# A change to a kernel

A Trainium2 kernel in raw Bass. Each change is traced through the code before it is run; then its result is given, and at the end why.

## The inputs

The reference program's inputs, by name, type and shape:

~~~text
x: float32 [128, 64, 256]
cond_256: float32 [128, 64]
L0_cond_weight: float32 [256]
L0_cond_bias: float32 [256]
L0_cond_lin_w: float32 [256, 64]
L0_cond_lin_b: float32 [256]
L1_cond_attn_gamma_w: float32 [256, 64]
L1_cond_attn_beta_w: float32 [256, 64]
L1_cond_W_q: float32 [256, 256]
L1_cond_W_k: float32 [256, 256]
L1_cond_W_v: float32 [256, 256]
L1_cond_W_o: float32 [256, 256]
L1_cond_attn_alpha_w: float32 [256, 64]
L1_cond_ffn_gamma_w: float32 [256, 64]
L1_cond_ffn_beta_w: float32 [256, 64]
L1_cond_gate_w: float32 [1024, 256]
L1_cond_hidden_w: float32 [1024, 256]
L1_cond_out_w: float32 [256, 1024]
L1_cond_out_b: float32 [256]
L1_cond_ffn_alpha_w: float32 [256, 64]
~~~

## The kernel

This version passes the check below. Parts that the changes do not touch are left out, as marked.

~~~python
from contextlib import ExitStack
import concourse.bass as bass
from concourse import mybir
ALU = mybir.AluOpType
ACT = mybir.ActivationFunctionType
F32 = mybir.dt.float32
F32R = mybir.dt.float32r
AX_X = mybir.AxisListType.X
P = 128
BATCH, SEQ, D = 128, 64, 256
HEADS, DH, HID, COND = 16, 16, 1024, 64
TOKENS = BATCH * SEQ
KT = D // P
HT = HID // P
BLK = 512
TILES = BLK // P
NBLK = TOKENS // BLK
PART = BLK // 2
PSEQ = PART // SEQ
NPART = 2 * NBLK
HALF = P // 2
NC = 4
VW = 2 * DH
SCALE = (HEADS / D) ** 0.5
ROOT_D = D ** -0.5
LN_EPS, RMS_EPS = 1e-5, 1e-6
SHIFT, A_GAMMA, A_BETA, A_ALPHA, F_GAMMA, F_BETA, F_ALPHA = range(7)
WQ, WK, WV, WO = range(4)
LN_W, LN_B, LIN_B, OUT_B = range(4)
RES = 5
FFN_AT = 12
FIRST_SLOT = -8
FFN_STEPS = 4 * NPART
LAST_SLOT = FFN_AT + FFN_STEPS + 2
SPLITS = {-4: (0, 2), -3: (4,), -2: (6,), 1: (5,), 3: (7,), 6: (8,), 9: (1,), 11: (3,), 12: (9,), 13: (10,), 14: (11,)}
SPLIT_ORDER = [c for chunks in SPLITS.values() for c in chunks]
OUT_W_AT = -3
QUAD = 32
def conditioned_block(nc, x, cond_t, mod_w, feat_vecs, attn_w, gate_w, hidden_w, out_w, identity, head_mask, out_t):
    with ExitStack() as ctx:
        def sb(name, shape, dt=F32):
            return ctx.enter_context(nc.sbuf_tensor(name, shape, dt))
        def sem(name):
            return ctx.enter_context(nc.semaphore(name))
        psum = ctx.enter_context(nc.psum_tensor("psum", [P, 8, BLK], F32))
        bank = [psum[:, i] for i in range(8)]
        gate_bank, hidden_bank, y_bank = bank[0], bank[1], bank[2]
        norm_bank, work = bank[1], bank[7]
        score_bank = bank[3:7]
        scores = [psum[:, 3:7, 2 * i * P:(2 * i + 1) * P].rearrange("p r (a k) -> p r a k", k=SEQ) for i in range(2)]
        attended_t = psum[:, 3:7, P:2 * P].rearrange("p s (h t) -> p h s t", h=2)
        mod = sb("mod", [P, 7, KT, BATCH])
        vecs = sb("vecs", [P, 4, KT])
        w_sq = sb("w_sq", [P, KT])
# ... lines 55 to 63 left out
        ffn_hi = sb("ffn_hi", [P, 3, KT * HID], F32R)
        ffn_lo = sb("ffn_lo", [P, 3, KT * HID], F32R)
# ... lines 66 to 95 left out
        tanh = sb("tanh", [P, BLK])
        late = sb("late", [P, 4 * BLK])
        prod_hi = [sb(f"prod_hi{i}", [P, BLK], F32R) for i in range(2)]
        prod_lo = [sb(f"prod_lo{i}", [P, BLK], F32R) for i in range(2)]
        gated_f = late[:, 0:KT * PART].rearrange("p (k c) -> p k c", k=KT)
        prod, act_gate = late[:, 2 * BLK:3 * BLK], late[:, 3 * BLK:4 * BLK]
# ... lines 102 to 130 left out
        gate_mm, tanh_made, act_made, hidden_mm = sem("gate_mm"), sem("tanh_made"), sem("act_made"), sem("hidden_mm")
        prod_made, prod_hi_made, prod_lo_made = sem("prod_made"), sem("prod_hi_made"), sem("prod_lo_made")
        out_mm, gated_f_made, y_made = sem("out_mm"), sem("gated_f_made"), sem("y_made")
        last_gated, last_made = sem("last_gated"), sem("last_made")
        block = ctx.enter_context(nc.Block())
        def is_part(m):
            return 0 <= m < NPART
        def is_seq(g):
            return 0 <= g < BATCH
        def is_step(f):
            return 0 <= f < FFN_STEPS
        def wide(g):
            return g < FFN_AT
        def turn_bank(g):
            return gate_bank if g % 2 else y_bank if wide(g) else work
        def early_out(m):
            return PSEQ * (m + 1) + 3 < FFN_AT
        def out_bank(m):
            return norm_bank if early_out(m) else work
        def is_group(grp):
            return is_part(grp + 2) or is_part(grp - 2)
        def norm_step(s):
            return 3 if s in (-2, -1) else s % PSEQ
        def split_no(c):
            return SPLIT_ORDER.index(c) + 1
        def norm_cols(grp, n):
            return slice(0 if is_part(grp + 2) else 2 * n, 4 * n if is_part(grp - 2) else 2 * n)
        def part_mod(row, m):
            return mod[:, row, :, m * PSEQ:(m + 1) * PSEQ].unsqueeze(3).broadcast_to([P, KT, PSEQ, SEQ])
        def kt_mod(row, kt, m):
            return mod[:, row, kt, m * PSEQ:(m + 1) * PSEQ].unsqueeze(2).broadcast_to([P, PSEQ, SEQ])
        def by_seq(ap):
            return ap.rearrange("p (s t) -> p s t", t=SEQ)
        def kt_by_seq(ap):
            return ap.rearrange("p k (s t) -> p k s t", t=SEQ)
        def res_part(m):
            return x_res[:, m // 2 % RES, :, m % 2 * PART:(m % 2 + 1) * PART]
        def proj_bank(w, m):
            return y_bank if m == 0 and w in (WQ, WV) else work
        def by_kt(ap):
            return ap.rearrange("p (k c) -> p k c", k=KT)
        def mod_bank(i, width):
            return bank[(0, 2, 3, 4)[i // 4]][:, i % 4 * P:i % 4 * P + width]
        def split_cols(w, i):
            return w[:, i].rearrange("p k d -> p (k d)")
        def raw_weight(i):
            return w_raw[:, i * KT * D:(i + 1) * KT * D]
        def ffn_cols(w, c):
            return w[:].rearrange("p w c -> p (w c)")[:, c * BLK:(c + 1) * BLK]
        def raw_cols(c):
            return ffn_raw[c // 4][:, c % 4 * BLK:(c % 4 + 1) * BLK]
        @block.sync
        def _(sp):
            def load_x(b):
                sp.dma_start(xin[b % 2][:], x[b * BLK:(b + 1) * BLK, :].rearrange("(t p) d -> p t d", p=P)
                             ).then_inc(x_loaded[b % 2], 16)
            def load_half(i):
                sp.dma_start(xin[0][:, 2 * i:2 * i + 2], x[i * PART:(i + 1) * PART, :].rearrange("(t p) d -> p t d", p=P)
                             ).then_inc(half_loaded if i == 0 else x_loaded[0], 16)
            def load_mod(first, last, signal):
                sp.dma_start(mod_stage[:, first * D:last * D].rearrange("p (w d) -> p w d", d=D),
                             mod_w[first:last].rearrange("w c d -> c w d")).then_inc(signal, 16)
            def store(m):
                sp.wait_ge(y_made, m + 1)
                sp.dma_start(out_t.rearrange("(k p) c -> p k c", p=P)[:, :, m * PART:(m + 1) * PART], res_part(m)
                             ).then_inc(stored[m // 2 % RES], 16)
            sp.dma_start(cond_sb[0:COND, 0:BATCH], cond_t).then_inc(mod_loaded, 16)
            load_mod(SHIFT, A_BETA, mod_loaded)
            load_half(0)
            sp.dma_start(ident[:], identity).then_inc(loaded, 16)
            sp.dma_start(vecs[:], feat_vecs).then_inc(loaded, 16)
            sp.dma_start(mask[:], head_mask).then_inc(loaded, 16)
            load_half(1)
            load_mod(A_BETA, F_ALPHA + 1, rest_loaded)
            sp.dma_start(w_raw[:].rearrange("p (w k d) -> p w k d", w=4, k=KT),
                         attn_w.rearrange("w (k p) d -> p w k d", p=P)).then_inc(attn_loaded, 16)
            load_x(1)
            for i, w in enumerate((gate_w, hidden_w)):
                sp.dma_start(ffn_raw[i].rearrange("p (k h) -> p k h", k=KT),
                             w.rearrange("(k p) h -> p k h", p=P)).then_inc(ffn_loaded, 16)
            for s in range(FIRST_SLOT, LAST_SLOT):
                if s == OUT_W_AT:
                    sp.wait_ge(w_lo_made, 4)
                    sp.dma_start(ffn_raw[2].rearrange("p (t d) -> p t d", t=HT),
                                 out_w.rearrange("(t p) d -> p t d", p=P)).then_inc(out_w_loaded, 16)
                if (s + 4) % (2 * PSEQ) == 0 and (s + 4) // (2 * PSEQ) + 2 < NBLK:
                    sp.wait_ge(x_turned, (s + 4) // PSEQ + 2)
                    load_x((s + 4) // (2 * PSEQ) + 2)
                m = (s - FFN_AT - PSEQ - 1) // PSEQ
                if (s - FFN_AT - 1) % PSEQ == 0 and 0 <= m < NPART - 1:
                    store(m)
            for kt in range(KT):
                sp.wait_ge(last_made, kt + 1)
                sp.dma_start(out_t[kt * P:(kt + 1) * P, TOKENS - PART:TOKENS], res_part(NPART - 1)[:, kt]
                             ).then_inc(stored[(NBLK - 1) % RES], 16)
            for i in range(RES):
                sp.wait_ge(stored[i], 16 * (KT * len(range(i, NBLK, RES)) + (i == (NBLK - 1) % RES)))
        @block.tensor
        def _(pe):
            def three_pass(out, stat_hi, stat_lo, mov_hi, mov_lo, first, last):
                pe.matmul(out, stat_hi, mov_hi, start=first, stop=False)
                pe.matmul(out, stat_hi, mov_lo, start=False, stop=False)
                return pe.matmul(out, stat_lo, mov_hi, start=False, stop=last)
            def modulation(first, rows):
                for i in range(first * KT, (first + rows) * KT):
                    row, kt = i // KT, i % KT
                    mm = pe.matmul(mod_bank(i, P), mod_stage[:, row * D + kt * P:row * D + (kt + 1) * P],
                                   cond_sb[0:COND, 0:BATCH], start=True, stop=True)
                mm.then_inc(mod_mm, 1)
            def norm_bank_read(j, grp):
                if j == 0 and is_part(grp + 2):
                    pe.wait_ge(res_made, 2 * (grp + 2) + 2)
                if j == 1 and is_group(grp):
                    pe.wait_ge(ms_read, grp + 3)
                if j == 2 and is_part(grp + 2):
                    pe.wait_ge(scaled_a, grp + 3)
                if j == 2 and is_part(grp - 2):
                    pe.wait_ge(scaled_f, grp - 1)
            def norm_bank_free(s):
                norm_bank_read(2 if s in (4, 8) else norm_step(s - 1), (s - 1) // PSEQ)
                if s % PSEQ == 0 and s >= 2 * PSEQ and early_out(s // PSEQ - 2):
                    pe.wait_ge(gated_a_made, s // PSEQ - 1)
                if s - FFN_AT >= 1:
                    pe.wait_ge(prod_made, min(s - FFN_AT, FFN_STEPS))
            def turn_x(m):
                pe.wait_ge(x_normed, m + 1)
                for i in range(2):
                    for kt in range(KT):
                        mm = pe.transpose(norm_bank[:, kt * PART + i * P:kt * PART + (i + 1) * P],
                                          xin[m // 2 % 2][:, m % 2 * 2 + i, kt * P:(kt + 1) * P], ident[:])
                mm.then_inc(x_turned, 1)
            def turn_squares(grp):
                if is_part(grp + 2):
                    pe.wait_ge(sq_sum_a, grp + 3)
                    for i in range(2):
                        mm = pe.transpose(norm_bank[:, i * P:(i + 1) * P], square_sum_a[:, i * P:(i + 1) * P], ident[:])
                if is_part(grp - 2):
                    pe.wait_ge(sq_sum_f, grp - 1)
                    for i in range(2):
                        mm = pe.transpose(norm_bank[:, (2 + i) * P:(3 + i) * P], square_sum_f[:, i * P:(i + 1) * P], ident[:])
                mm.then_inc(ms_mm, 1)
            def spread_inverses(grp):
                pe.wait_ge(inv_made, grp + 3)
                cols = norm_cols(grp, 1)
                for i in range(cols.start, cols.stop):
                    mm = pe.transpose(norm_bank[:, i * P:(i + 1) * P], mean_sq[:, i:i + 1].broadcast_to([P, P]),
                                      ident[:])
                mm.then_inc(inv_spread, 1)
            def project(w, m):
                out = proj_bank(w, m)
# ... lines 281 to 297 left out
            def queries(m):
                if m >= 1:
                    pe.wait_ge(k_out, m + 1)
                project(WQ, m).then_inc(q_mm, 1)
            def values(m):
                pe.wait_ge(q_out, m + 1)
                for t in range(2):
                    tok = slice(t * P, (t + 1) * P)
                    for kt in range(KT):
                        mm = three_pass(proj_bank(WV, m)[:, t * D:(t + 1) * D], xn_hi[:, kt, tok], xn_lo[:, kt, tok],
                                        w_hi[:, WV, kt], w_lo[:, WV, kt], kt == 0, kt == KT - 1)
                mm.then_inc(v_mm, 1)
            def attention_out(m):
                pe.wait_ge(att_lo_made, m + 1)
# ... lines 312 to 315 left out
                else:
                    pe.wait_ge(v_out, min(m + 3, NPART))
                if m + 3 > NPART:
                    pe.wait_ge(gated_a_made, m)
                for mt in range(KT):
                    for hh in range(2):
                        mm = three_pass(out_bank(m)[:, mt * PART:(mt + 1) * PART], w_hi[:, WO, hh, mt * P:(mt + 1) * P],
                                        w_lo[:, WO, hh, mt * P:(mt + 1) * P], att_hi[:, hh], att_lo[:, hh],
                                        hh == 0, hh == 1)
                mm.then_inc(wo_mm, 1)
            def score_banks_free(s):
                if is_seq(s - 1):
                    pe.wait_ge(scores_read, s)
                if s % PSEQ == 0 and is_part(s // PSEQ - 2):
                    pe.wait_ge(att_lo_made, s // PSEQ - 1)
            def score(g):
# ... lines 332 to 336 left out
                for kt in range(KT):
                    for r in range(4):
                        rows = slice(r * QUAD, (r + 1) * QUAD)
                        mm = pe.matmul(score_bank[r][kt * SEQ:(kt + 1) * SEQ, g % 2 * 2 * P:(g % 2 * 2 + 1) * P], q_heads[rows, m % 2, kt, j],
                                       k_heads[rows, m % 2, kt, j], start=True, stop=True)
                mm.then_inc(scored, 1)
            def turn_bank_free(g):
                grp = (g + 2) // PSEQ
                if g % 2 == 1:
                    if g + 1 - FFN_AT >= 1:
                        pe.wait_ge(act_made, g + 1 - FFN_AT)
                elif g == 0:
                    pe.wait_ge(v_out, 1)
# ... lines 350 to 357 left out
            def turn_probs(g):
                pe.wait_ge(probs_made, g + 1)
                turn_bank_free(g)
                for r in range(4):
                    mm = pe.transpose(turn_bank(g)[:, r * P:(r + 1) * P], probs[g % 4][:, r * P:(r + 1) * P],
                                      ident[:])
                mm.then_inc(probs_turned, 1)
            def turn_copied(s):
                if s % 2 == 0 and is_seq(s - 2) and not wide(s - 2):
                    pe.wait_ge(probsT_out, s - 1)
            def times_values(g):
# ... lines 369 to 372 left out
                for hh in range(2):
                    for c in range(NC):
                        at = (2 * hh + c % 2) * P + c // 2 * SEQ
                        mm = pe.matmul(score_bank[j][c * VW:(c + 1) * VW, (2 + hh) * SEQ:(3 + hh) * SEQ],
                                       v_diag[:, m % 2, j, 2 * c + hh], probsT[g % 2][:, at:at + SEQ],
                                       start=True, stop=True)
                mm.then_inc(attended, 1)
            def up(out, which, t, m):
                for kt in range(KT):
                    cols = slice(kt * HID + t * P, kt * HID + (t + 1) * P)
                    mm = three_pass(out, ffn_hi[:, which, cols], ffn_lo[:, which, cols], xf_hi[m % 2][:, kt],
                                    xf_lo[m % 2][:, kt], kt == 0, kt == KT - 1)
                return mm
            def gate(f):
                m, q = f // PSEQ, f % PSEQ
                if f == 0:
                    pe.wait_ge(ffn_lo_made, split_no(6))
                if f == 2:
                    pe.wait_ge(ffn_lo_made, split_no(3))
                if q == 0:
                    pe.wait_ge(lo_f, m + 1)
                if f >= 1:
                    pe.wait_ge(act_made, f)
                if f % 2 == 0 and is_seq(f + FFN_AT - 1):
                    pe.wait_ge(probsT_out, f + FFN_AT)
                for u in range(2):
                    mm = up(gate_bank[:, u * PART:(u + 1) * PART], 0, 2 * q + u, m)
                mm.then_inc(gate_mm, 1)
            def hidden(f):
                m, q = f // PSEQ, f % PSEQ
                if f >= 1:
                    pe.wait_ge(prod_made, f)
                norm_bank_read(norm_step(f + FFN_AT), (f + FFN_AT) // PSEQ)
                for u in range(2):
                    mm = up(hidden_bank[:, u * PART:(u + 1) * PART], 1, 2 * q + u, m)
                mm.then_inc(hidden_mm, 1)
            def down(f):
                m, q = f // PSEQ, f % PSEQ
                pe.wait_ge(prod_lo_made, f + 1)
                if f < PSEQ:
                    pe.wait_ge(ffn_lo_made, split_no(8 + f))
                if q == 0 and m >= 1:
                    pe.wait_ge(gated_f_made, m)
                for mt in range(KT):
                    for u in range(2):
                        cols = slice((2 * q + u) * D + mt * P, (2 * q + u) * D + (mt + 1) * P)
                        tok = slice(u * PART, (u + 1) * PART)
                        out = y_bank[:, mt * PART:(mt + 1) * PART]
                        hi = prod_hi[f % 2][:, tok]
                        pe.matmul(out, ffn_hi[:, 2, cols], hi, start=q == 0 and mt == 0 and u == 0, stop=False)
                        pe.matmul(out, ffn_hi[:, 2, cols], prod_lo[f % 2][:, tok], start=False, stop=False)
                        mm = pe.matmul(out, ffn_lo[:, 2, cols], hi, start=False,
                                       stop=q == 3 and mt == KT - 1 and u == 1)
                mm.then_inc(out_mm, 1)
            pe.wait_ge(mod_loaded, 16 * 2)
            modulation(SHIFT, 2)
            pe.wait_ge(loaded, 16 * 3)
            pe.wait_ge(consts_set, 1)
            for s in range(FIRST_SLOT, LAST_SLOT):
                grp, j, f = s // PSEQ, s % PSEQ, s - FFN_AT
                if s % 2 == 0:
                    for g in (s - 2, s - 1):
                        if is_seq(g) and not wide(s):
                            turn_probs(g)
                    score_banks_free(s)
                    for g in (s - 4, s - 3):
                        if is_seq(g):
# ... lines 440 to 467 left out
                if s == FIRST_SLOT + 5:
                    turn_squares(grp)
                if j == 2 and 2 <= grp + 1 < NPART:
                    values(grp + 1)
                if s == 1:
                    keys(1)
                if s == 2:
                    queries(1)
                if s % 2 == 0 and 0 < s < FFN_AT:
                    turn_probs(s - 2)
                    turn_probs(s - 1)
                if s == 3:
                    values(1)
                if j == 3 and is_part(grp - 1):
                    attention_out(grp - 1)
                if j == 1 and is_group(grp) and s >= 0:
                    norm_bank_free(s)
                    turn_squares(grp)
                if is_step(f):
                    gate(f)
                    hidden(f)
                if is_step(f - 1):
                    down(f - 1)
        @block.vector
        def _(dve):
            def token_stats(b, t):
                if t == 0:
                    dve.wait_ge(x_loaded[b % 2], 16 * (b // 2 + 1))
                    if b >= 1:
                        dve.wait_ge(var_made, b + 1)
                op = dve.bn_stats(stats[:, t], xin[b % 2][:, t])
                if t == TILES - 1:
                    op.then_inc(stats_made, 1)
            def merge_stats(b, no, tiles=slice(0, TILES)):
                even_mean, odd_mean = stats[:, tiles, 1], stats[:, tiles, 4]
                dve.wait_ge(stats_made, no)
                dve.tensor_tensor(merge[:, 0, tiles], even_mean, odd_mean, ALU.add)
                dve.tensor_tensor(merge[:, 1, tiles], even_mean, odd_mean, ALU.subtract)
                dve.tensor_tensor(merge[:, 2, tiles], stats[:, tiles, 2], stats[:, tiles, 5], ALU.add).then_inc(merged, 1)
                dve.wait_ge(merged, 2 * no - 1)
                dve.tensor_scalar(mean[b % 2][:, tiles], merge[:, 0, tiles], 0.5, None, ALU.mult)
                dve.scalar_tensor_tensor(out=merge[:, 3, tiles], in0=merge[:, 1, tiles], scalar=0.25,
                                         in1=merge[:, 1, tiles], op0=ALU.mult, op1=ALU.mult)
                dve.tensor_scalar(merge[:, 4, tiles], merge[:, 2, tiles], 1.0 / D, LN_EPS, ALU.mult, ALU.add
                                  ).then_inc(merged, 1)
                dve.wait_ge(merged, 2 * no)
                dve.tensor_tensor(rstd[b % 2][:, tiles], merge[:, 3, tiles], merge[:, 4, tiles], ALU.add
                                  ).then_inc(var_made, 1)
            def half_stats(i):
                dve.wait_ge(half_loaded if i == 0 else x_loaded[0], 16)
                for t in (2 * i, 2 * i + 1):
                    op = dve.bn_stats(stats[:, t], xin[0][:, t])
                op.then_inc(stats_made, 1)
                merge_stats(0, i + 1, slice(2 * i, 2 * i + 2))
            def normalise_half(b, i, no):
                dve.wait_ge(rstd_made, no)
                for t in (2 * i, 2 * i + 1):
                    op = dve.tensor_scalar(xin[b][:, t], xin[b][:, t], mean[b][:, t:t + 1], rstd[b][:, t:t + 1],
                                           ALU.subtract, ALU.mult)
                op.then_inc(x_normed, 1)
            def make_residual(m):
# ... lines 529 to 536 left out
                for kt in range(KT):
                    dve.scalar_tensor_tensor(out=by_seq(res_part(m)[:, kt]), in0=by_seq(norm_bank[:, kt * PART:(kt + 1) * PART]),
                                             scalar=w_sq[:, kt:kt + 1], in1=kt_mod(SHIFT, kt, m),
                                             op0=ALU.mult, op1=ALU.add).then_inc(res_made, 1)
            def find_least(g):
                dve.wait_ge(scored, g + 2 - g % 2)
                if g >= 2:
                    dve.wait_ge(scores_read, g - 1)
                dve.tensor_reduce(least[g % 2][:].rearrange("p (r a) -> p r a", r=4), scores[g % 2], AX_X, ALU.min
                                  ).then_inc(least_made, 1)
            def centre(g):
                dve.wait_ge(least_made, g + 1)
                if g >= 4:
                    dve.wait_ge(probs_turned, g - 3)
                dve.tensor_tensor(probs[g % 4][:].rearrange("p (r a k) -> p r a k", r=4, k=SEQ), scores[g % 2],
                                  least[g % 2][:].rearrange("p (r a) -> p r a", r=4).unsqueeze(3)
                                  .broadcast_to([P, 4, 2, SEQ]), ALU.subtract).then_inc(scores_read, 1)
            def invert_sums(g):
                if wide(g):
# ... lines 556 to 558 left out
                dve.tensor_reduce(row_sum[g % 2][:], probs[g % 4][:].rearrange("p (h k) -> p h k", k=SEQ), AX_X,
                                  ALU.add).then_inc(sum_made, 1)
                dve.wait_ge(sum_made, g + 1)
                if g >= 2:
                    dve.wait_ge(probs_made, g - 1)
                dve.reciprocal(inv_sum[g % 2][:], row_sum[g % 2][:]).then_inc(inv_sum_made, 1)
            def attended_lo(m):
                dve.wait_ge(att_hi_made, m + 1)
                dve.tensor_tensor(kt_by_seq(att_lo[:]), attended_t, kt_by_seq(att_hi[:].bitcast(F32)), ALU.subtract
                                  ).then_inc(att_lo_made, 1)
# ... lines 569 to 576 left out
            def mean_squares_out(grp):
                dve.wait_ge(ms_mm, grp + 3)
                if grp >= -1:
                    dve.wait_ge(inv_spread, grp + 2)
                cols = norm_cols(grp, 1)
                dve.tensor_reduce(square_mean[:, cols], norm_bank.rearrange("p (n c) -> p n c", c=P)[:, cols], AX_X, ALU.add
                                  ).then_inc(ms_read, 1)
                dve.wait_ge(ms_read, grp + 3)
                dve.tensor_scalar(mean_sq[:, cols], square_mean[:, cols], RMS_EPS, None, ALU.add).then_inc(ms_out, 1)
            def scale_by_rms(normed, first):
                return dve.tensor_tensor(normed[:], normed[:],
                                         norm_bank[:, first:first + PART].unsqueeze(1).broadcast_to([P, KT, PART]),
                                         ALU.mult)
            def scale_a(m):
                dve.wait_ge(inv_spread, m + 1)
                dve.wait_ge(gamma_a, m + 1)
                scale_by_rms(normed_a, 0).then_inc(scaled_a, 1)
            def scale_f(m):
                dve.wait_ge(inv_spread, m + 5)
                dve.wait_ge(gamma_f, m + 1)
                scale_by_rms(normed_f, PART).then_inc(scaled_f, 1)
            def ffn_split_lo(m):
                dve.wait_ge(hi_f, m + 1)
                dve.tensor_tensor(xf_lo[m % 2][:], normed_f[:], xf_hi[m % 2][:].bitcast(F32), ALU.subtract
                                  ).then_inc(lo_f, 1)
            def activate(f):
                dve.wait_ge(tanh_made, f + 1)
                if f >= 1:
                    dve.wait_ge(prod_made, f)
                dve.scalar_tensor_tensor(out=act_gate, in0=tanh[:], scalar=1.0, in1=gate_bank,
                                         op0=ALU.add, op1=ALU.mult).then_inc(act_made, 1)
            def product(f):
                dve.wait_ge(act_made, f + 1)
                dve.wait_ge(hidden_mm, f + 1)
                if f >= 1:
                    dve.wait_ge(prod_lo_made, f)
                dve.tensor_tensor(prod, hidden_bank, act_gate, ALU.mult).then_inc(prod_made, 1)
            def product_lo(f):
                dve.wait_ge(prod_hi_made, f + 1)
                if f >= 2:
                    dve.wait_ge(out_mm, f - 1)
                dve.tensor_tensor(prod_lo[f % 2][:], prod, prod_hi[f % 2][:].bitcast(F32), ALU.subtract
                                  ).then_inc(prod_lo_made, 1)
            def gate_part(m, mt):
                return dve.scalar_tensor_tensor(out=by_seq(gated_f[:, mt]),
                                                in0=by_seq(y_bank[:, mt * PART:(mt + 1) * PART]),
                                                scalar=vecs[:, OUT_B, mt:mt + 1], in1=kt_mod(F_ALPHA, mt, m),
                                                op0=ALU.add, op1=ALU.mult)
            def gate_ffn(m):
                dve.wait_ge(out_mm, PSEQ * (m + 1))
                if m >= 1:
                    dve.wait_ge(y_made, m)
                for mt in range(KT):
                    op = gate_part(m, mt)
                op.then_inc(gated_f_made, 1)
            def finish_last(m):
                dve.wait_ge(out_mm, PSEQ * (m + 1))
                dve.wait_ge(y_made, m)
                for mt in range(KT):
                    gate_part(m, mt).then_inc(last_gated, 1)
                    dve.wait_ge(last_gated, mt + 1)
                    dve.tensor_tensor(res_part(m)[:, mt], res_part(m)[:, mt], gated_f[:, mt], ALU.add
                                      ).then_inc(last_made, 1)
            def split_ffn_weights(c):
                dve.wait_ge(ffn_hi_made, split_no(c))
                dve.scalar_tensor_tensor(out=ffn_cols(ffn_lo, c), in0=raw_cols(c), scalar=1.0 if c < 8 else 0.5,
                                         in1=ffn_cols(ffn_hi, c).bitcast(F32), op0=ALU.mult, op1=ALU.subtract
                                         ).then_inc(ffn_lo_made, 1)
            def split_attention_weights(w):
                dve.wait_ge(w_hi_made, w + 1)
                dve.tensor_tensor(split_cols(w_lo, w), raw_weight(w), split_cols(w_hi, w).bitcast(F32), ALU.subtract
                                  ).then_inc(w_lo_made, 1)
            half_stats(0)
            dve.wait_ge(loaded, 16 * 3)
            dve.tensor_tensor(scaled_bias[:], vecs[:, LN_W], vecs[:, LN_B], ALU.mult).then_inc(shift_made, 1)
            dve.tensor_tensor(w_sq[:], vecs[:, LN_W], vecs[:, LN_W], ALU.mult)
            dve.tensor_tensor(pair[:], mask[:, 0:2], mask[:, 2:4], ALU.add).then_inc(pairs_made, 1)
            dve.wait_ge(shift_made, 1)
            dve.tensor_tensor(shift_vec[:], scaled_bias[:], vecs[:, LN_B], ALU.add).then_inc(shift_made, 1)
            normalise_half(0, 0, 1)
            dve.wait_ge(shift_made, 2)
            dve.wait_ge(mod_out, 1)
            for kt in range(KT):
                op = dve.tensor_scalar(mod[:, SHIFT, kt], mod[:, SHIFT, kt], vecs[:, LN_W, kt:kt + 1],
                                       shift_vec[:, kt:kt + 1], ALU.mult, ALU.add)
            op.then_inc(shift_made, 1)
            half_stats(1)
            for s in range(FIRST_SLOT, LAST_SLOT):
                grp, j, f = s // PSEQ, s % PSEQ, s - FFN_AT
                if j == 1 and 0 <= grp - 4 < NPART - 1:
                    gate_ffn(grp - 4)
                if j == 1 and grp - 4 == NPART - 1:
                    finish_last(grp - 4)
                if j == 1 and is_group(grp):
                    mean_squares_out(grp)
                if is_step(f - 1):
                    product_lo(f - 1)
                if s % 2 == 0:
                    for g in (s, s + 1):
                        if is_seq(g):
                            find_least(g)
                            if wide(g):
                                centre(g)
                    if s == 0:
                        scale_a(1)
                if s == FIRST_SLOT + 2:
                    scale_a(0)
                if j == 0 and is_part(grp + 2):
                    make_residual(grp + 2)
                if j == 2 and s >= 0 and is_part(grp + 2):
                    scale_a(grp + 2)
                if j == 2 and is_part(grp - 2) and not wide(s):
                    scale_f(grp - 2)
                if j == 2 and is_part(grp - 1) and wide(s):
# ... lines 691 to 704 left out
                    split_attention_weights(WQ)
                    split_attention_weights(WK)
                if s == FIRST_SLOT + 2:
                    split_attention_weights(WV)
                    split_attention_weights(WO)
                if s == FIRST_SLOT + 4:
                    for t in range(TILES):
                        token_stats(1, t)
                    merge_stats(1, 3)
                if s == FIRST_SLOT + 6:
                    normalise_half(1, 0, 3)
                    normalise_half(1, 1, 3)
                if is_step(f):
                    activate(f)
                    product(f)
                if j == 3 and is_part(grp - 2):
                    ffn_split_lo(grp - 2)
                if grp % 2 == 0 and 2 <= (grp + 4) // 2 < NBLK:
                    token_stats((grp + 4) // 2, j)
                    if j == 3:
                        merge_stats((grp + 4) // 2, (grp + 4) // 2 + 2)
                for c in SPLITS.get(s if s < 0 else s - 1, ()) if s != 0 else ():
                    split_ffn_weights(c)
        @block.scalar
        def _(act):
            def square_a(m):
                act.wait_ge(res_made, 2 * m + 2)
                if m >= 1:
                    act.wait_ge(sq_sum_a, m)
                act.activation(squares_a[:], res_part(m), ACT.Square, scale=ROOT_D).then_inc(squared_a, 1)
            def square_f(m):
                act.wait_ge(resid_made, m + 1)
                if m >= 1:
                    act.wait_ge(sq_sum_f, m)
                act.activation(squares_f[:], res_part(m), ACT.Square, scale=ROOT_D).then_inc(squared_f, 1)
            def split_hi_a(m):
                act.wait_ge(xn_a, m + 1)
                if m >= 1:
                    act.wait_ge(v_mm, m)
                act.activation(xn_hi[:], normed_a[:], ACT.Copy).then_inc(hi_a, 1)
            def split_hi_f(m):
                act.wait_ge(xn_f, m + 1)
                if m >= 2:
                    act.wait_ge(hidden_mm, PSEQ * (m - 1))
                act.activation(xf_hi[m % 2][:], normed_f[:], ACT.Copy).then_inc(hi_f, 1)
            def keys_out(m):
                act.wait_ge(k_mm, m + 1)
# ... lines 752 to 757 left out
            def queries_out(m):
                act.wait_ge(q_mm, m + 1)
                if m >= 2:
                    act.wait_ge(scored, PSEQ * (m - 1))
                act.activation(q_heads[:, m % 2].rearrange("p k s t -> p (k s t)"), proj_bank(WQ, m), ACT.Copy, scale=-SCALE
                               ).then_inc(q_out, 1)
            def values_out(m):
                act.wait_ge(v_mm, m + 1)
                if m >= 2:
                    act.wait_ge(attended, PSEQ * (m - 1))
                for s in range(2):
                    for ho in range(2):
                        src = proj_bank(WV, m)[s * HALF:(s + 1) * HALF].rearrange("p (t c w) -> p t c w", t=2, w=VW)
                        dst = v_diag[ho * HALF:(ho + 1) * HALF, m % 2].rearrange("p (t s) c w -> p t s c w", s=2)
                        op = act.activation(dst[:, :, s, :, ho * DH:(ho + 1) * DH],
                                            src[:, :, :, ho * DH:(ho + 1) * DH], ACT.Copy)
                op.then_inc(v_out, 1)
            def score_minima_found(g):
                act.wait_ge(least_made, g + 2)
                if wide(g):
                    act.wait_ge(scores_read, g + 2)
            def exponentials(g):
                if wide(g):
                    act.wait_ge(scores_read, g + 1)
                    act.activation(probs[g % 4][:], probs[g % 4][:], ACT.Exp, scale=-1.0).then_inc(exp_made, 1)
                    return
                score_minima_found(g - g % 2)
                if g % PSEQ == 3 and is_part(g // PSEQ - 1):
                    act.wait_ge(att_lo_made, g // PSEQ)
                act.wait_ge(probs_turned, g - 3)
                for h in range(8):
                    op = act.activation(probs[g % 4][:, h * SEQ:(h + 1) * SEQ], scores[g % 2][:, h // 2, h % 2], ACT.Exp,
                                        bias=least[g % 2][:, h:h + 1], scale=-1.0)
                op.then_inc(scores_read, 1)
            def probs_out(g):
                act.wait_ge(probs_turned, g + 1)
                if g >= 2:
                    act.wait_ge(attended, g - 1)
                act.activation(probsT[g % 2][:], turn_bank(g), ACT.Copy).then_inc(probsT_out, 1)
            def attended_hi(m):
                g = PSEQ * (m + 1) + 2
                act.wait_ge(attended, PSEQ * (m + 1))
                if is_seq(g):
                    score_minima_found(g)
                if m >= 1:
                    act.wait_ge(wo_mm, m)
                act.activation(kt_by_seq(att_hi[:]), attended_t, ACT.Copy).then_inc(att_hi_made, 1)
            def half_tanh(f):
                act.wait_ge(gate_mm, f + 1)
                if f >= 1:
                    act.wait_ge(act_made, f)
                act.activation(tanh[:], gate_bank, ACT.Tanh, scale=0.5).then_inc(tanh_made, 1)
            def product_hi(f):
                act.wait_ge(prod_made, f + 1)
                if f >= 2:
                    act.wait_ge(out_mm, f - 1)
                act.activation(prod_hi[f % 2][:], prod, ACT.Copy).then_inc(prod_hi_made, 1)
            def split_ffn_weights(c):
                if c == 0:
                    act.wait_ge(ffn_loaded, 32)
                if c == 8:
                    act.wait_ge(out_w_loaded, 16)
                act.activation(ffn_cols(ffn_hi, c), raw_cols(c), ACT.Copy,
                               scale=1.0 if c < 8 else 0.5).then_inc(ffn_hi_made, 1)
            def mod_rows(rows, first):
                width = (rows.stop - rows.start) * KT * P
                act.activation(mod[:, rows].rearrange("p w k s -> p (w k s)"), mod_bank(first, width), ACT.Copy
                               ).then_inc(mod_out, 1)
            def split_attention_weights():
                act.wait_ge(attn_loaded, 16)
                for w in (WQ, WK, WV, WO):
                    act.activation(split_cols(w_hi, w), raw_weight(w), ACT.Copy).then_inc(w_hi_made, 1)
            act.wait_ge(consts_set, 1)
            act.activation(warm[:, 1:2], warm[:, 0:1], ACT.Tanh)
# ... lines 832 to 839 left out
            for s in range(FIRST_SLOT, LAST_SLOT):
# ... lines 841 to 881 left out
                for c in SPLITS.get(s, ()):
                    if s < 0:
                        split_ffn_weights(c)
                if j == 0 and is_part(grp + 1) and not 0 <= s < FFN_AT:
                    keys_out(grp + 1)
                if j == 1 and is_part(grp + 1) and grp != 0:
                    queries_out(grp + 1)
                if j == 2 and 2 <= grp + 1 < NPART:
                    values_out(grp + 1)
                if s == 1:
                    keys_out(1)
                if j == 3 and s >= 0 and is_part(grp + 2):
                    split_hi_a(grp + 2)
                if j == 3 and is_part(grp - 2):
                    split_hi_f(grp - 2)
                if s == 3:
                    values_out(1)
                if is_step(f):
                    half_tanh(f)
                if s % 2 == 0 and is_seq(s + 1) and not wide(s + 1):
                    exponentials(s + 1)
                if is_step(f):
                    product_hi(f)
                for c in SPLITS.get(s, ()):
                    if s >= 0:
                        split_ffn_weights(c)
        @block.gpsimd
        def _(pool):
            def token_rstd(b):
                pool.wait_ge(var_made, b + 2)
                pool.tensor_tensor(rstd[b % 2][:], rstd[b % 2][:], minus_half[:], ALU.pow).then_inc(rstd_made, 1)
            def half_rstd(i):
                tiles = slice(2 * i, 2 * i + 2)
                pool.wait_ge(var_made, i + 1)
                pool.tensor_tensor(rstd[0][:, tiles], rstd[0][:, tiles], minus_half[:, tiles], ALU.pow
                                   ).then_inc(rstd_made, 1)
            def inverse_rms(grp):
                pool.wait_ge(ms_out, grp + 3)
                cols = norm_cols(grp, 1)
                pool.tensor_tensor(mean_sq[:, cols], mean_sq[:, cols], minus_half[:, cols], ALU.pow
                                   ).then_inc(inv_made, 1)
            def sum_squares_a(m):
                pool.wait_ge(squared_a, m + 1)
                if m >= 1:
                    pool.wait_ge(ms_mm, m)
                pool.tensor_tensor(square_sum_a[:], squares_a[:, 0], squares_a[:, 1], ALU.add).then_inc(sq_sum_a, 1)
            def sum_squares_f(m):
                pool.wait_ge(squared_f, m + 1)
                if m >= 1:
                    pool.wait_ge(ms_mm, m + 4)
                pool.tensor_tensor(square_sum_f[:], squares_f[:, 0], squares_f[:, 1], ALU.add).then_inc(sq_sum_f, 1)
            def apply_gamma_a(m):
                if m == 0:
# ... lines 935 to 940 left out
            def apply_beta_a(m):
                if m == 0:
                    pool.wait_ge(mod_out, 3)
                pool.wait_ge(scaled_a, m + 1)
                pool.tensor_tensor(kt_by_seq(normed_a[:]), kt_by_seq(normed_a[:]), part_mod(A_BETA, m), ALU.add
                                   ).then_inc(xn_a, 1)
            def split_lo_a(m):
                pool.wait_ge(hi_a, m + 1)
                pool.tensor_tensor(xn_lo[:], normed_a[:], xn_hi[:].bitcast(F32), ALU.subtract).then_inc(lo_a, 1)
            def apply_gamma_f(m):
                if m == 0:
# ... lines 952 to 957 left out
            def apply_beta_f(m):
                pool.wait_ge(scaled_f, m + 1)
                pool.tensor_tensor(kt_by_seq(normed_f[:]), kt_by_seq(normed_f[:]), part_mod(F_BETA, m), ALU.add
                                   ).then_inc(xn_f, 1)
# ... lines 962 to 968 left out
            def normalise_probs(g):
                pool.wait_ge(inv_sum_made, g + 1)
                by_head = probs[g % 4][:].rearrange("p (h k) -> p h k", k=SEQ)
                pool.tensor_tensor(by_head, by_head, inv_sum[g % 2][:].unsqueeze(2).broadcast_to([P, 8, SEQ]), ALU.mult
                                   ).then_inc(probs_made, 1)
            def add_attention(m):
                pool.wait_ge(gated_a_made, m + 1)
                pool.tensor_tensor(res_part(m), res_part(m), gated_a[:], ALU.add).then_inc(resid_made, 1)
            def add_ffn(m):
                pool.wait_ge(gated_f_made, m + 1)
                pool.tensor_tensor(res_part(m), res_part(m), gated_f, ALU.add).then_inc(y_made, 1)
            pool.memset(warm[:], 1.0 / D)
            pool.memset(minus_half[:], -0.5).then_inc(consts_set, 1)
# ... lines 982 to 1030 left out
def kernel(**inputs):
# ... lines 1032 to 1059 left out
    for name, v in arrays.items():
        v = np.ascontiguousarray(v)
        feeds[f"{name}_dram"] = v
        args.append(nc.dram_tensor(f"{name}_dram", v.shape, mb.dt.from_np(v.dtype), kind="ExternalInput").ap())
    args.append(nc.dram_tensor("out_t_dram", (D, TOKENS), F32, kind="ExternalOutput").ap())
# ... lines 1065 to 1069 left out
~~~

## The check

Each version is built for the chip and then run in the instruction-level simulator with its race detector on. The run must end, and the outputs must be finite and agree with the reference within bounds. A version can fail by a data race, a semaphore race, a deadlock, NaN or inf, wrong values, a read of memory that it has not written, or a refusal by the build. The simulator fills memory that was never written with NaN and refuses most reads of bytes that still belong to an earlier tile.

## Change 1, to the kernel above

~~~diff
--- before.py
+++ after.py
@@ -32,6 +32,7 @@
 FIRST_SLOT = -8
 FFN_STEPS = 4 * NPART
 LAST_SLOT = FFN_AT + FFN_STEPS + 2
+LAST_STEP = FFN_STEPS - 1
 SPLITS = {-4: (0, 2), -3: (4,), -2: (6,), 1: (5,), 3: (7,), 6: (8,), 9: (1,), 11: (3,), 12: (9,), 13: (10,), 14: (11,)}
 SPLIT_ORDER = [c for chunks in SPLITS.values() for c in chunks]
 OUT_W_AT = -3
@@ -147,6 +148,14 @@
             return PSEQ * (m + 1) + 3 < FFN_AT
         def out_bank(m):
             return norm_bank if early_out(m) else work
+        def gate_out(f, u):
+            return (score_bank[0] if f == LAST_STEP and u else gate_bank)[:, u * PART:(u + 1) * PART]
+        def hidden_out(f, u):
+            return (score_bank[1] if f == LAST_STEP and u else hidden_bank)[:, u * PART:(u + 1) * PART]
+        def y_out(m, mt):
+            return (score_bank[2] if m == NPART - 1 and mt else y_bank)[:, mt * PART:(mt + 1) * PART]
+        def half(ap, u):
+            return ap[:, u * PART:(u + 1) * PART]
         def is_group(grp):
             return is_part(grp + 2) or is_part(grp - 2)
         def norm_step(s):
@@ -383,7 +392,7 @@
                     mm = three_pass(out, ffn_hi[:, which, cols], ffn_lo[:, which, cols], xf_hi[m % 2][:, kt],
                                     xf_lo[m % 2][:, kt], kt == 0, kt == KT - 1)
                 return mm
-            def gate(f):
+            def gate_wait(f):
                 m, q = f // PSEQ, f % PSEQ
                 if f == 0:
                     pe.wait_ge(ffn_lo_made, split_no(6))
@@ -395,16 +404,27 @@
                     pe.wait_ge(act_made, f)
                 if f % 2 == 0 and is_seq(f + FFN_AT - 1):
                     pe.wait_ge(probsT_out, f + FFN_AT)
+            def gate(f):
+                m, q = f // PSEQ, f % PSEQ
+                gate_wait(f)
                 for u in range(2):
-                    mm = up(gate_bank[:, u * PART:(u + 1) * PART], 0, 2 * q + u, m)
+                    mm = up(gate_out(f, u), 0, 2 * q + u, m)
                 mm.then_inc(gate_mm, 1)
+            def last_step():
+                f, m = LAST_STEP, NPART - 1
+                gate_wait(f)
+                for u in range(2):
+                    up(gate_out(f, u), 0, 6 + u, m).then_inc(gate_mm, 1)
+                    if u == 0:
+                        pe.wait_ge(prod_made, f)
+                    up(hidden_out(f, u), 1, 6 + u, m).then_inc(hidden_mm, 1)
             def hidden(f):
                 m, q = f // PSEQ, f % PSEQ
                 if f >= 1:
                     pe.wait_ge(prod_made, f)
                 norm_bank_read(norm_step(f + FFN_AT), (f + FFN_AT) // PSEQ)
                 for u in range(2):
-                    mm = up(hidden_bank[:, u * PART:(u + 1) * PART], 1, 2 * q + u, m)
+                    mm = up(hidden_out(f, u), 1, 2 * q + u, m)
                 mm.then_inc(hidden_mm, 1)
             def down(f):
                 m, q = f // PSEQ, f % PSEQ
@@ -415,15 +435,24 @@
                     pe.wait_ge(gated_f_made, m)
                 for mt in range(KT):
                     for u in range(2):
-                        cols = slice((2 * q + u) * D + mt * P, (2 * q + u) * D + (mt + 1) * P)
-                        tok = slice(u * PART, (u + 1) * PART)
-                        out = y_bank[:, mt * PART:(mt + 1) * PART]
-                        hi = prod_hi[f % 2][:, tok]
-                        pe.matmul(out, ffn_hi[:, 2, cols], hi, start=q == 0 and mt == 0 and u == 0, stop=False)
-                        pe.matmul(out, ffn_hi[:, 2, cols], prod_lo[f % 2][:, tok], start=False, stop=False)
-                        mm = pe.matmul(out, ffn_lo[:, 2, cols], hi, start=False,
-                                       stop=q == 3 and mt == KT - 1 and u == 1)
+                        mm = down_tile(f, mt, u)
                 mm.then_inc(out_mm, 1)
+            def down_tile(f, mt, u):
+                m, q = f // PSEQ, f % PSEQ
+                cols = slice((2 * q + u) * D + mt * P, (2 * q + u) * D + (mt + 1) * P)
+                out, hi = y_out(m, mt), half(prod_hi[f % 2], u)
+                first = q == 0 and u == 0 and (mt == 0 or m == NPART - 1)
+                pe.matmul(out, ffn_hi[:, 2, cols], hi, start=first, stop=False)
+                pe.matmul(out, ffn_hi[:, 2, cols], half(prod_lo[f % 2], u), start=False, stop=False)
+                return pe.matmul(out, ffn_lo[:, 2, cols], hi, start=False,
+                                 stop=q == 3 and u == 1 and (mt == KT - 1 or m == NPART - 1))
+            def last_down():
+                for u in range(2):
+                    pe.wait_ge(prod_lo_made, LAST_STEP + 1 + u)
+                    for mt in range(KT):
+                        mm = down_tile(LAST_STEP, mt, u)
+                        if u == 1:
+                            mm.then_inc(out_mm, 1)
             pe.wait_ge(mod_loaded, 16 * 2)
             modulation(SHIFT, 2)
             pe.wait_ge(loaded, 16 * 3)
@@ -483,11 +512,17 @@
                 if j == 1 and is_group(grp) and s >= 0:
                     norm_bank_free(s)
                     turn_squares(grp)
-                if is_step(f):
+                down_first = j % 2 == 0 and s >= BATCH - PSEQ and 1 <= f <= LAST_STEP
+                if down_first:
+                    down(f - 1)
+                if is_step(f) and f < LAST_STEP:
                     gate(f)
                     hidden(f)
-                if is_step(f - 1):
+                if f == LAST_STEP:
+                    last_step()
+                if 1 <= f <= LAST_STEP and not down_first:
                     down(f - 1)
+            last_down()
         @block.vector
         def _(dve):
             def token_stats(b, t):
@@ -611,6 +646,26 @@
                 if f >= 1:
                     dve.wait_ge(prod_lo_made, f)
                 dve.tensor_tensor(prod, hidden_bank, act_gate, ALU.mult).then_inc(prod_made, 1)
+            def activate_last():
+                for u in range(2):
+                    dve.wait_ge(tanh_made, LAST_STEP + 1 + u)
+                    if u == 0:
+                        dve.wait_ge(prod_made, LAST_STEP)
+                    dve.scalar_tensor_tensor(out=half(act_gate, u), in0=half(tanh, u), scalar=1.0,
+                                             in1=gate_out(LAST_STEP, u), op0=ALU.add, op1=ALU.mult).then_inc(act_made, 1)
+                    dve.wait_ge(act_made, LAST_STEP + 1 + u)
+                    dve.wait_ge(hidden_mm, LAST_STEP + 1 + u)
+                    if u == 0:
+                        dve.wait_ge(prod_lo_made, LAST_STEP)
+                    dve.tensor_tensor(half(prod, u), hidden_out(LAST_STEP, u), half(act_gate, u), ALU.mult
+                                      ).then_inc(prod_made, 1)
+            def product_lo_last():
+                for u in range(2):
+                    dve.wait_ge(prod_hi_made, LAST_STEP + 1 + u)
+                    if u == 0:
+                        dve.wait_ge(out_mm, LAST_STEP - 1)
+                    dve.tensor_tensor(half(prod_lo[LAST_STEP % 2], u), half(prod, u),
+                                      half(prod_hi[LAST_STEP % 2], u).bitcast(F32), ALU.subtract).then_inc(prod_lo_made, 1)
             def product_lo(f):
                 dve.wait_ge(prod_hi_made, f + 1)
                 if f >= 2:
@@ -619,7 +674,7 @@
                                   ).then_inc(prod_lo_made, 1)
             def gate_part(m, mt):
                 return dve.scalar_tensor_tensor(out=by_seq(gated_f[:, mt]),
-                                                in0=by_seq(y_bank[:, mt * PART:(mt + 1) * PART]),
+                                                in0=by_seq(y_out(m, mt)),
                                                 scalar=vecs[:, OUT_B, mt:mt + 1], in1=kt_mod(F_ALPHA, mt, m),
                                                 op0=ALU.add, op1=ALU.mult)
             def gate_ffn(m):
@@ -630,9 +685,9 @@
                     op = gate_part(m, mt)
                 op.then_inc(gated_f_made, 1)
             def finish_last(m):
-                dve.wait_ge(out_mm, PSEQ * (m + 1))
                 dve.wait_ge(y_made, m)
                 for mt in range(KT):
+                    dve.wait_ge(out_mm, PSEQ * (m + 1) + mt)
                     gate_part(m, mt).then_inc(last_gated, 1)
                     dve.wait_ge(last_gated, mt + 1)
                     dve.tensor_tensor(res_part(m)[:, mt], res_part(m)[:, mt], gated_f[:, mt], ALU.add
@@ -665,11 +720,9 @@
                 grp, j, f = s // PSEQ, s % PSEQ, s - FFN_AT
                 if j == 1 and 0 <= grp - 4 < NPART - 1:
                     gate_ffn(grp - 4)
-                if j == 1 and grp - 4 == NPART - 1:
-                    finish_last(grp - 4)
                 if j == 1 and is_group(grp):
                     mean_squares_out(grp)
-                if is_step(f - 1):
+                if 1 <= f <= LAST_STEP:
                     product_lo(f - 1)
                 if s % 2 == 0:
                     for g in (s, s + 1):
@@ -714,10 +767,12 @@
                 if s == FIRST_SLOT + 6:
                     normalise_half(1, 0, 3)
                     normalise_half(1, 1, 3)
-                if is_step(f):
+                if j == 3 and is_part(grp - 2) and s >= BATCH:
+                    ffn_split_lo(grp - 2)
+                if is_step(f) and f < LAST_STEP:
                     activate(f)
                     product(f)
-                if j == 3 and is_part(grp - 2):
+                if j == 3 and is_part(grp - 2) and s < BATCH:
                     ffn_split_lo(grp - 2)
                 if grp % 2 == 0 and 2 <= (grp + 4) // 2 < NBLK:
                     token_stats((grp + 4) // 2, j)
@@ -725,6 +780,9 @@
                         merge_stats((grp + 4) // 2, (grp + 4) // 2 + 2)
                 for c in SPLITS.get(s if s < 0 else s - 1, ()) if s != 0 else ():
                     split_ffn_weights(c)
+            activate_last()
+            product_lo_last()
+            finish_last(NPART - 1)
         @block.scalar
         def _(act):
             def square_a(m):
@@ -807,6 +865,18 @@
                 if f >= 1:
                     act.wait_ge(act_made, f)
                 act.activation(tanh[:], gate_bank, ACT.Tanh, scale=0.5).then_inc(tanh_made, 1)
+            def tanh_last():
+                for u in range(2):
+                    act.wait_ge(gate_mm, LAST_STEP + 1 + u)
+                    if u == 0:
+                        act.wait_ge(act_made, LAST_STEP)
+                    act.activation(half(tanh, u), gate_out(LAST_STEP, u), ACT.Tanh, scale=0.5).then_inc(tanh_made, 1)
+            def product_hi_last():
+                for u in range(2):
+                    act.wait_ge(prod_made, LAST_STEP + 1 + u)
+                    if u == 0:
+                        act.wait_ge(out_mm, LAST_STEP - 1)
+                    act.activation(half(prod_hi[LAST_STEP % 2], u), half(prod, u), ACT.Copy).then_inc(prod_hi_made, 1)
             def product_hi(f):
                 act.wait_ge(prod_made, f + 1)
                 if f >= 2:
@@ -896,15 +966,17 @@
                     split_hi_f(grp - 2)
                 if s == 3:
                     values_out(1)
-                if is_step(f):
+                if is_step(f) and f < LAST_STEP:
                     half_tanh(f)
                 if s % 2 == 0 and is_seq(s + 1) and not wide(s + 1):
                     exponentials(s + 1)
-                if is_step(f):
+                if is_step(f) and f < LAST_STEP:
                     product_hi(f)
                 for c in SPLITS.get(s, ()):
                     if s >= 0:
                         split_ffn_weights(c)
+            tanh_last()
+            product_hi_last()
         @block.gpsimd
         def _(pool):
             def token_rstd(b):
~~~

### Trace

1. The diff, hunk by hunk.
 - LAST_STEP = FFN_STEPS - 1 = 127, with NPART = 32 and LAST_SLOT = 142.
 - gate_out and hidden_out send step 127, u=1, to banks 3 and 4, columns 256:512. y_out sends part 31, mt=1, to bank 5. half slices 256 columns.
 - gate_wait is split out of gate. last_step interleaves gate and hidden per half and increments gate_mm and hidden_mm twice.
 - down_tile carries new start/stop flags. last_down waits on prod_lo_made 128 and 129 and increments out_mm twice.
 - The PE loop adds down_first for even slots from 124, and the last step and last down leave the loop.
 - DVE gains activate_last and product_lo_last. finish_last waits per mt. ffn_split_lo moves before activate from s=128.
 - ACT gains tanh_last and product_hi_last.

2. Trip counts. Step f runs at s=f+12. Slot 139 has f=127, j=3. The PE there runs last_step() and then down(126), since down_first needs even j. Slots 140 and 141 have f=128 and 129, and `1 <= f <= LAST_STEP` is false. So down covers 0..126 once each, and last_down does 127. DVE product_lo covers 0..126 and activate covers 0..126. No step is lost or doubled.

3. Are banks 3, 4 and 5 idle when part 31 takes them? down(124) at s=137 is the first writer of bank 5. The last scores and attended data belong to g=127, and attention_out(31) runs at s=131 (grp 32) with `pe.wait_ge(att_lo_made, m + 1)`, value 32. attended_lo(31) is the last DVE reader of attended_t, and it waits on att_hi_made, the ACT reader. The exponentials of g=127 feed probs, whose product with values sets attended 128, which attended_hi(31) awaits. All readers of banks 3..6 are therefore finished before the PE passes slot 131. Only step 127 uses banks 3 and 4, later still.

4. Accumulation bits. For part 31, `first` is true at q=0, u=0 for both mt, in banks 2 and 5. The Trainium skill's PSUM page says a start clears the whole 2 KiB bank's bits over the written quadrants. Could the second start spoil the first group? It lies in bank 5, the first in bank 2, so it does not. Parts below 31 keep one start per shared bank, with mt=1 finding clear bits. In step 127 each half of gate and hidden has its own start on kt==0. The last down order (u0 mt0, u0 mt1, u1 mt0, u1 mt1) has no start, and stop falls at u=1 for each bank.

5. last_step waits. gate_wait(127) waits act_made 127, after activate(126) has read gate_bank. The lo_f wait of q=0 was passed at step 124. Hidden u=0 waits prod_made 127, so product(126) has left bank 1. The removed call norm_bank_read(norm_step(139), 34) has j=3, for which no branch waits, so nothing is lost. scale_f(31), the last norm_bank reader, was awaited by hidden(122) at s=134 through scaled_f 32.

6. Concurrent bank use. After gate_mm 128 the ACT reads bank 0 while the PE writes hidden u=0 in bank 1, gate u=1 in bank 3 and hidden u=1 in bank 4. DVE reads bank 0 only after tanh_made 128, and bank 1 only after hidden_mm 128. ACT then reads bank 3 after gate_mm 129, and DVE reads bank 3 only after tanh_made 129 and bank 4 after hidden_mm 129. down(126) uses banks 2 and 5. No pair of engines meets in a bank.

7. SBUF halves. tanh half 0 overwrites data read by activate(126), closed by act_made 127. act_gate was read by product(126), closed by `dve.wait_ge(prod_made, LAST_STEP)`. prod was read by product_hi(126) and product_lo(126). The former is awaited inside product_lo(126) through prod_hi_made 127, the latter by prod_lo_made 127. Half 1 of each buffer was freed by the same waits.

8. Same-engine reads on DVE. act_gate half u is read after act_made 128 + u. prod half u returns through ACT: product_hi_last waits prod_made 128 + u, and product_lo_last waits prod_hi_made 128 + u. The VectorE page says queue order alone leaves such a read stale, and each one here has a wait.

9. prod_hi[1] and prod_lo[1] were last read by down(125), which makes out_mm 126. Both new writers wait `out_mm, LAST_STEP - 1`, which is 126. last_down waits prod_lo_made 128 for u=0 and 129 for u=1, and each implies the matching prod_hi half.

10. Counts at the end. out_mm is 127 after down(126). The u=1 tiles give 128 (mt=0) and 129 (mt=1), one PE in program order. finish_last waits 4*32 + mt = 128, 129. With mt=0 DVE reads bank 2 while the PE may write bank 5, which is a different bank. y_made 31 guards gated_f. Each changed semaphore has one incrementing engine, so thresholds are unambiguous.

11. Does down_first lock up? At s=124 the PE waits prod_lo_made 112 before gate(112). product_lo(111) stands ahead of activate(112) on DVE, and needs product_hi(111) from ACT slot 123, which needs product(111) of slot 123. None needs gate(112). At j=0 and j=2, step f-1 has q=3 and q=1, so the gated_f_made wait is not involved. s=138, with down(125), behaves alike.

12. Does ffn_split_lo ahead of activate lock up? It applies at s=131 (m=30) and s=135 (m=31). It waits hi_f, set by split_hi_f ahead of half_tanh on ACT, which waits xn_f and hidden_mm 116 or 120. Those steps ended at 115 and 119, before f=119 and 123. apply_beta_f follows scaled_f from the preceding slot. No printed wait in that chain needs act_made or prod_made of the current step. The pool loop order and gate_attention are left out. Reuse of xf_lo is covered by the hidden_mm wait carried through hi_f.

13. End of queues. tanh_last precedes product_hi_last. Its second half needs gate_mm 129, which needs only prod_made 127. DVE needs tanh_made 129 before product_lo_last, and that also arrives. After down(126) the PE has one more wait before last_down, prod_made 128 in norm_bank_free(140), which the u=0 half of activate_last gives.

14. Operands: PSUM is fp32, each DVE instruction has at most one PSUM tensor input, and each matmul writes 256 columns in one bank. prod_hi halves are written as F32R by ACT as before.

15. Weighing: no fault was found. The riskiest new access is down(124) opening bank 5, closed by `pe.wait_ge(att_lo_made, m + 1)` at s=131. A remaining doubt is the unseen pool order in step 12. The forecast is that the version passes.

Verdict before the run: it passes the check (chance of passing: 92 in 100).

### Result

The version passed the check. It also gave the right result on a Trainium2 chip.

## Why change 1 passed

A near version failed with a data race:

~~~text
RaceCondition: Single-core race (core 0)
READ(prod_hi1) without proper synchronization with prior op WRITE(prod_hi1) which is Activation instruction #1733, but this READ is only synchronized with Activation instructions through #1732.
Prior Instruction I-17934 : ACT Activation wait:S[prod_made]>=129 out=[dt.float32r@prod_hi1_set+256:[[512, 128], [1, 256]]] in=[dt.float32@late_set+1280:[[2048, 128], [1, 256]], 0, 1, 0] func=ActivationFunctionType.Copy  update:S[prod_hi_made]++1
[cut]
~~~

From that version to this one:

~~~diff
--- before.py
+++ after.py
@@ -513,5 +513,5 @@
                     norm_bank_free(s)
                     turn_squares(grp)
-                down_first = j % 2 == 0 and s >= BATCH - PSEQ and is_step(f - 1)
+                down_first = j % 2 == 0 and s >= BATCH - PSEQ and 1 <= f <= LAST_STEP
                 if down_first:
                     down(f - 1)
@@ -521,5 +521,5 @@
                 if f == LAST_STEP:
                     last_step()
-                if is_step(f - 1) and f <= LAST_STEP and not down_first:
+                if 1 <= f <= LAST_STEP and not down_first:
                     down(f - 1)
             last_down()
@@ -723,5 +723,5 @@
                 if j == 1 and is_group(grp):
                     mean_squares_out(grp)
-                if is_step(f - 1) and f <= LAST_STEP:
+                if 1 <= f <= LAST_STEP:
                     product_lo(f - 1)
                 if s % 2 == 0:
~~~

The easiest place to break was which call performs the final down-projection. In the last step `prod_hi[1]` and `prod_lo[1]` are filled in halves, so `prod_lo_made` 128 covers only columns 0:256 and 129 covers 256:512. The generic `down(127)` waits only for `f + 1`, which is 128, yet reads both halves. `last_down` waits `LAST_STEP + 1 + u` before each half.

The guard `1 <= f <= LAST_STEP` ends the in-loop calls at `down(126)`. In the near version `is_step(f - 1)` was still true at f=128. Slot 140 has j=0, so `down_first` held and `down(127)` ran ahead of `last_down()`.

The message fits. The unordered write is the ACT copy waiting `prod_made>=129` into `prod_hi1_set+256`, the u=1 half, and the read is synchronized only through the activation before it. The reader is likely a matmul of that extra `down(127)`, since the message does not print it. The extra call would also have raised `out_mm` to 128 early and added step 127 twice (not run).

The deciding rule comes from the code's semaphore counts and the message: a wait must cover the increment of every half that is read. The other opening risk, bank 5 at `down(124)`, is closed by `pe.wait_ge(att_lo_made, m + 1)` at slot 131.

The trace in hindsight. The forecast was right. Step 2 decided it: slots 140 and 141 give f=128 and 129, so neither reaches `down(f - 1)`, and step 127 is left to `last_down`. Step 9 supplies the other half, the waits for `prod_lo_made` 128 and 129. One sentence of step 1 is false: on the PE only the last down leaves the loop, while `last_step()` is still called inside it at slot 139, as step 2 says. Step 15 named bank 5 as the riskiest access, while the near version broke at the loop bound that step 2 had checked. Step 12 rested on a Pool order that is left out, and step 3 touches `times_values`, whose opening lines are left out and whose printed lines show no wait. The passing run settles for the simulator that the reordered `down` and `ffn_split_lo` calls do not deadlock, and the stated chip run gave the right result.

To carry over. When the last trip of a pipelined loop is split into halves with extra semaphore counts, evaluate every guard of the generic consumer at the trips after it, and confirm that no generic call still waits for the first half's count while reading both.
